# A change to a kernel

A Trainium2 kernel in raw Bass. Each change is traced through the code before it is run; then its result is given, and at the end why.

## The inputs

The reference program's inputs, by name, type and shape:

~~~text
x: float32 [64, 128, 256]
ctx_768: float32 [64, 128, 192]
L0_xattn_Wq: float32 [256, 1024]
L0_xattn_Wkv: float32 [192, 2048]
L0_xattn_Wproj: float32 [1024, 256]
L0_xattn_bproj: float32 [256]
L0_ffn_gate_w: float32 [8, 256]
L0_ffn_expert_w: float32 [8, 256, 256]
L0_ffn_expert_b: float32 [8, 256]
L0_ffn_combine_w: float32 [256, 256]
~~~

## The kernel

This version passes the check below. Parts that the changes do not touch are left out, as marked.

~~~python
from contextlib import ExitStack
import concourse.bass as bass
from concourse import mybir
P = 128
F32 = mybir.dt.float32
F32R = mybir.dt.float32r
U32 = mybir.dt.uint32
I32 = mybir.dt.int32
ALU = mybir.AluOpType
ACT = mybir.ActivationFunctionType
AX_X = mybir.AxisListType.X
HALF = 64
HEAD_PAIRS = 8
# ... lines 14 to 20 stand in the diff
    1: [("value", 2, 0)],
    2: [("value", 3, 0)],
    3: [("turn_x1", 0, -1)],
    4: [("gate", 0, -1), ("turn_x", 0, 1)],
# ... lines 25 to 31 left out
def wait(eng, sem, count):
    if count > 0:
        eng.wait_ge(sem, count)
class Plan:
    def __init__(self, pairs):
        assert sum(CHUNKS) == pairs
        self.ends = [sum(CHUNKS[:c + 1]) for c in range(len(CHUNKS))]
# ... lines 39 to 56 stand in the diff
            mid, late = [], []
            for kind, k, off in ATTENTION_JOBS.get(u, []):
                if 0 <= i + off < pairs:
# ... lines 60 to 75 stand in the diff
        n = self.place[kind, k] - BANKS
        return self.order[n] if n >= 0 else None
def xattn_moe_kernel(nc, x, ctxT, wq, wkv, wkv_rest, wproj, bproj, gateT, expertT, expert_b, combineT, out):
    pairs = x.shape[0] // (2 * P)
    C = x.shape[1]
    D = wq.shape[1]
# ... lines 82 to 91 stand in the diff
    x1_pairs = x1_kept.rearrange("(j t p) c -> j p t c", t=2, p=P)
    sorted_x = nc.dram_tensor("sorted_x", [ROWS, C], F32, kind="Internal").ap()
    sorted_y = [nc.dram_tensor(f"sorted_y{c}", [n * P, C], F32, kind="Internal").ap() for c, n in enumerate(plan.blocks)]
    expert_table = nc.dram_tensor("expert_table", [REGIONS * P, 4 * C], F32, kind="Internal").ap()
    bias_table = nc.dram_tensor("bias_table", [REGIONS * 2, C], F32, kind="Internal").ap()
    with ExitStack() as stack:
        def sb(name, shape, dt=F32):
            return stack.enter_context(nc.sbuf_tensor(name, shape, dt))
        def sem(name):
            return stack.enter_context(nc.semaphore(name))
        def hilo(name, shape):
            return [sb(name + "_hi", shape, F32R), sb(name + "_lo", shape, F32R)]
# ... lines 104 to 113 left out
        ones_s = sb("ones_s", [P, P], F32R)
        minus_half = sb("minus_half", [P, 2])
        eps = sb("eps", [P, 2])
        expert_no = sb("expert_no", [P, REGIONS])
# ... lines 118 to 127 stand in the diff
        x_raw = sb("x_raw", [P, 2, C])
        c_raw = sb("c_raw", [P, 2, N2])
# ... lines 130 to 142 stand in the diff
        before_f = gate_s[:, 0:P]
        w_block = [sb(f"w_block{r}", [P, 4, C], F32R) for r in range(RING)]
        b_block = [sb(f"b_block{r}", [P, C], F32R) for r in range(RING)]
        xbT = [hilo(f"xbT{b}", [P, 2, P]) for b in range(2)]
        mT_s = hilo("mT_s", [P, 2, N2])
        stage = sb("stage", [P, 4, 2 * D])
        flat_stage = stage[:, :, :].rearrange("p a n -> p (a n)")
        taken = [0]
        def carve(n, rows):
            at = taken[0]
            taken[0] = at + rows * n
            assert taken[0] <= 8 * D
            piece = flat_stage[:, at:at + rows * n]
            return piece if rows == 1 else piece.rearrange("p (r n) -> p r n", r=rows)
# ... lines 157 to 166 stand in the diff
        stats = [sb(f"stats{n}", [P, 2, 6]) for n in (1, 2)]
        mv = [sb(f"mv{n}", [P, 2, 2]) for n in (1, 2)]
        var_eps = [sb(f"var_eps{n}", [P, 2]) for n in (1, 2)]
        rstd = [sb(f"rstd{n}", [P, 2]) for n in (1, 2)]
        neg_max = [sb(f"neg_max{b}", [P, 4]) for b in range(2)]
        sums = [sb(f"sums{b}", [P, 4]) for b in range(2)]
# ... lines 173 to 187 left out
        row_of = sb("row_of", [P, 4, 4], U32)
        y_row_of = sb("y_row_of", [P, pairs, 4], U32)
        filled = sb("filled", [P, REGIONS])
        begun = sb("begun", [P, REGIONS])
        rounded = [sb(f"rounded{n}", [P, REGIONS]) for n in range(3)]
        rows_new = sb("rows_new", [P, REGIONS])
        rows_to = sb("rows_to", [P, REGIONS])
        rows_from = sb("rows_from", [P, REGIONS])
        inside = [sb(f"inside{n}", [P, REGIONS]) for n in range(2)]
# ... lines 197 to 204 stand in the diff
        pT_ps = stack.enter_context(nc.psum_tensor("pT_ps", [P, 512], F32))
        o_ps = stack.enter_context(nc.psum_tensor("o_ps", [P, 512], F32))
        proj_ps = stack.enter_context(nc.psum_tensor("proj_ps", [P, 512], F32))
        gen_ps = [stack.enter_context(nc.psum_tensor(f"gen_ps{b}", [P, 512], F32)) for b in range(BANKS)]
        x_in, c_in, xres_in, gate_in, bias_in, ebias_in = (
            sem(n) for n in ("x_in", "c_in", "xres_in", "gate_in", "bias_in", "ebias_in"))
# ... lines 211 to 217 stand in the diff
            sem(n) for n in ("dump_cleared", "cleared", "clear_ready", "zero_ready"))
        x_block_in = [sem(f"x_block_in{r}") for r in range(RING)]
        w_block_in = [sem(f"w_block_in{r}") for r in range(RING)]
        b_block_in = [sem(f"b_block_in{r}") for r in range(RING)]
        y_stored = [sem(f"y_stored{r}") for r in range(RING)]
        gathered = [sem(f"gathered{b}") for b in range(2)]
        x1_back_in = [sem(f"x1_back_in{b}") for b in range(2)]
        out_stored = [sem(f"out_stored{b}") for b in range(2)]
        const_a, const_b, zeroed, const_r, const_c = (
            sem(n) for n in ("const_a", "const_b", "zeroed", "const_r", "const_c"))
        w_hi, w_lo_dve, w_lo_pool, gate_w_ready, ebias_hi, ebias_lo = (
            sem(n) for n in ("w_hi", "w_lo_dve", "w_lo_pool", "gate_w_ready", "ebias_hi", "ebias_lo"))
        qk_made, s_made, pT_made, o_made, proj_made = (
# ... lines 231 to 241 stand in the diff
            sem(n) for n in ("top_done", "route_step", "top_w_done", "hot_done", "rows_done", "blocks_done"))
        ctx_rest = sem("ctx_rest")
        ctx_lo, probs_done, xb_done, weighted, mixed_done = (
            sem(n) for n in ("ctx_lo", "probs_done", "xb_done", "weighted", "mixed_done"))
        eps_done = [sem(f"eps_done{n}") for n in (1, 2)]
        rstd_done = [sem(f"rstd_done{n}") for n in (1, 2)]
        block = stack.enter_context(nc.Block())
        def exists(j):
            return 0 <= j < pairs
# ... lines 251 to 253 left out
        def blocks_in_ring(r, n):
            return (n - r + RING - 1) // RING
        WEIGHTS = [
# ... lines 257 to 265 left out
        SPLIT = [
# ... lines 267 to 275 left out
        QSCALE = float(HALF) ** -0.5
        @block.sync
        def _(sp):
            def load_x(j):
                wait(sp, made["turn_x"], j)
                sp.dma_start(x_raw[:, :, :], x_pairs[j]).then_inc(x_in, 16)
            def load_ctx(j):
                wait(sp, ctx_hi, j)
# ... lines 284 to 289 stand in the diff
                of, to = WEIGHTS[n]
                sp.dma_start(to, of).then_inc(w_in[n], 16)
            def keep_expert(e):
                sp.wait_ge(w_lo_pool, 2 + e)
                of = w_block[e % RING][:, :, :].bitcast(F32).rearrange("p a n -> p (a n)")
                sp.dma_start(expert_table[e * P:(e + 1) * P, :], of).then_inc(table_stored[e % RING], 16)
                if e == E - 1:
                    sp.dma_start(expert_table[E * P:(E + 1) * P, :], of).then_inc(table_stored[e % RING], 16)
# ... lines 298 to 337 left out
            sp.dma_start(bias_raw[:, :], expert_b.rearrange("(e c) -> e c", c=C)).then_inc(ebias_in, 16)
            for n in range(4, 7):
                load_weights(n)
# ... lines 341 to 355 stand in the diff
                if i == 0:
# ... lines 357 to 379 stand in the diff
        @block.tensor
        def _(pe):
            def products(out_ap, terms, start=True, stop=True, skip=False):
                for n, (l, r) in enumerate(terms):
                    mm = pe.matmul(out_ap, l, r, start=start and n == 0, stop=stop and n == len(terms) - 1,
                                   skip_group_check=skip)
                return mm
            def three(lhs, rhs, pick_l, pick_r):
                return [(pick_l(lhs[a]), pick_r(rhs[b])) for a, b in ((0, 0), (0, 1), (1, 0))]
            def queries_keys(j, p):
# ... lines 390 to 395 left out
                cols = slice(p * P, (p + 1) * P)
                terms = []
                for a in range(2):
                    terms += three(wq_s, xT[j % 2], lambda w: w[:, a, cols], lambda y: y[:, a, :])
                products(qk_ps[:, 0:N2], terms)
                hi, lo = cT[j % 2]
                products(qk_ps[:, N2:2 * N2], [
                    (wkv0_s[0][:, cols], hi[:, 0, :]), (wkv0_s[0][:, cols], lo[:, :]), (wkv0_s[1][:, cols], hi[:, 0, :]),
# ... lines 404 to 414 stand in the diff
                wait(pe, pT_lo, j * HEAD_PAIRS + p)
                for k in range(4):
                    mm = pe.transpose(pT_ps[:, k * P:(k + 1) * P], probs[p % 2][:, k, :], ident[:, :])
                mm.then_inc(pT_made, 1)
            def attend(j, p):
# ... lines 420 to 426 stand in the diff
                mm.then_inc(o_made, 1)
            def project(j, p):
                pe.wait_ge(o_lo, j * HEAD_PAIRS + p + 1)
                if p == 0:
                    wait(pe, x1_done, j)
                    if j == 0:
                        pe.wait_ge(w_lo_pool, 1)
                for t in range(2):
                    mm = products(proj_ps[:, t * C:(t + 1) * C], three(
# ... lines 436 to 554 left out
        def _(act):
            def split_hi(sem_in, count, pieces, done):
                act.wait_ge(sem_in, count)
                for to, of in pieces:
                    last = act.copy(to, of)
                last.then_inc(done, 1)
            def weight_hi(n):
                raw, hi, _ = SPLIT[n]
# ... lines 563 to 571 left out
                act.activation(hi, raw, ACT.Copy, scale=QSCALE if n == 0 else 1.0).then_inc(w_hi, 1)
            def keys_values_ctx(j):
                act.wait_ge(c_in, (j + 1) * 16)
                wait(act, made["value"], 4 * (j - 2) + 4)
                wait(act, qk_made, (j - 2) * HEAD_PAIRS + 8)
                act.copy(cT[j % 2][0][:, :, :], c_raw[:, :, :]).then_inc(ctx_hi, 1)
            def exps(j, p):
# ... lines 579 to 607 stand in the diff
                bank = gen_ps[plan.bank("expert", n)]
                act.activation(th[n % 2], bank[:, 0:C], ACT.Tanh, scale=0.5).then_inc(tanh_done, 1)
            def general(s):
                for kind, n in plan.jobs_at[s, "mid"]:
                    bank = gen_ps[plan.bank(kind, n)]
# ... lines 613 to 616 left out
                    elif kind == "turn_x":
                        wait(act, qk_made, (n - 2) * HEAD_PAIRS + 8)
                        to = xT[n % 2][0][:, :, :].rearrange("p a n -> p (a n)")
                        split_hi(made[kind], n + 1, [(to, bank[:, :])], hi_of[kind])
                    elif kind == "turn_x1":
                        wait(act, made["gate"], n)
                        to = x1T[0][:, :, :].rearrange("p a n -> p (a n)")
# ... lines 624 to 677 left out
        def _(dve):
            def split_lo(hi_sem, count, pieces, done):
                dve.wait_ge(hi_sem, count)
                for lo, of, hi in pieces:
                    last = dve.tensor_tensor(lo, of, hi.bitcast(F32), ALU.subtract)
                last.then_inc(done, 1)
            def weight_lo(n):
                dve.wait_ge(w_hi, n + 1)
                raw, hi, lo = SPLIT[n]
# ... lines 687 to 689 left out
                else:
                    rows = HALF if n == 2 else P
                    dve.tensor_tensor(lo[0:rows, :], raw[0:rows, :], hi[0:rows, :].bitcast(F32),
                                      ALU.subtract).then_inc(w_lo_dve, 1)
            def norm_stats(n, src):
                for t in range(2):
                    dve.bn_stats(stats[n][:, t, :], src[:, t, :]).then_inc(bn_done[n], 1)
            def stats_ready(j, n):
                dve.wait_ge(bn_done[n], 2 * j + 2)
                wait(dve, (xn_done, xn2_done)[n], j)
# ... lines 700 to 711 stand in the diff
                dve.tensor_tensor(rest, c_raw[HALF:P, 1, :], rest.bitcast(F32), ALU.subtract).then_inc(ctx_rest, 1)
            def row_max(j, p):
                n = j * HEAD_PAIRS + p
                dve.wait_ge(s_made, n + 1)
                wait(dve, exp_done, n - 1)
                dve.tensor_reduce(neg_max[p % 2][:, :], s_ps[:, :].rearrange("p (k n) -> p k n", k=4), AX_X,
                                  ALU.max, negate=True).then_inc(max_done, 1)
            def inverse(j, p):
# ... lines 720 to 740 stand in the diff
                bank = gen_ps[plan.bank("expert", n)]
                dve.scalar_tensor_tensor(out=y_block[n % RING], in0=th[n % 2], scalar=1.0, in1=bank[:, 0:C],
                                         op0=ALU.add, op1=ALU.mult).then_inc(drained["expert"], 1)
# ... lines 744 to 757 stand in the diff
                parts = bank[:, 0:N2].rearrange("p (t n) -> p t n", t=2)[:, :, 0:2 * E]
                for t in range(2):
                    last = dve.tensor_reduce(logits[:, t, :], parts[:, t, :].rearrange("p (h e) -> p e h", h=2),
                                             AX_X, ALU.add)
                last.then_inc(drained["turn_gate"], 1)
            steps_made = [0]
            def link(ins):
                steps_made[0] += 1
                ins.then_inc(route_step, 1)
                dve.wait_ge(route_step, steps_made[0])
            def route_top(j):
                dve.wait_ge(drained["turn_gate"], j + 1)
                wait(dve, gate_exp_done, j)
                for t in range(2):
                    last = dve.max(top8[:, t, :], logits[:, t, :])
# ... lines 773 to 810 left out
            def list_blocks(c, j):
# ... lines 812 to 824 left out
                link(dve.tensor_reduce(block_at[:, :], picked[:, :, :], AX_X, ALU.add))
                dve.tensor_tensor(blocks[:, c, :], block_at[:, :], block_row[:, :], ALU.add).then_inc(blocks_done, 1)
                end, n = plan.ends[c], 4 * CHUNKS[c]
                rows = row_f[:, end - CHUNKS[c]:end, :].rearrange("p j k -> p (j k)")
                link(dve.tensor_tensor(shift[:, :], rows_from[:, 0:E], begun[:, 0:E], ALU.subtract))
                link(dve.tensor_tensor(shifts[:, 0:n, :], chosen[:, 0:n, :],
                                       shift[:, :].unsqueeze(1).broadcast_to([P, n, E]), ALU.mult))
# ... lines 832 to 844 stand in the diff
                    bank = gen_ps[plan.bank(kind, n)]
                    if kind == "value":
                        c, t = n % 4 // 2, n % 2
                        cols = slice(c * 512, (c + 1) * 512)
                        split_lo(hi_of[kind], n + 1, [(v_s[1][:, t, cols], bank[:, :], v_s[0][:, t, cols])],
                                 drained[kind])
                    elif kind in ("turn_x", "turn_x1", "turn_mixed"):
                        hi, lo = (y[:, :, :].rearrange("p a n -> p (a n)") for y in
                                  {"turn_x": xT[n % 2], "turn_x1": x1T, "turn_mixed": mT_s}[kind])
                        split_lo(hi_of[kind], n + 1, [(lo, bank[:, :], hi)], drained[kind])
                    elif kind == "turn_block":
                        hi, lo = (y[:, :, :].rearrange("p a n -> p (a n)") for y in xbT[n % 2])
# ... lines 857 to 867 left out
            for e in range(REGIONS):
                dve.memset(expert_no[:, e:e + 1], float(e))
                dve.memset(choices[:, 1, e:e + 1], float(e))
                dve.memset(begun[:, e:e + 1], float(e * REGION))
                dve.memset(filled[:, e:e + 1], float(e * REGION + (2 * P * P if e == E else 0)))
            dve.memset(zeros[:, :], 0.0)
            dve.memset(block_row[:, 1:2], 0.0)
            dve.memset(wkvr_s[1][HALF:P, :].bitcast(F32), 0.0).then_inc(const_a, 1)
# ... lines 876 to 895 stand in the diff
                    route_top(i - 1)
                if u == 0 and before:
                    pT(i - 1, 7)
                if u > 0 and now:
# ... lines 900 to 913 stand in the diff
                    stats_ready(i - 1, 1)
                if u == 4 and nxt:
# ... lines 916 to 923 stand in the diff
                    norm_merge(1)
                if u < 6 and now:
                    qk(i, u + 2)
                if u >= 6 and nxt:
                    qk(i + 1, u - 6)
                if u == 6 and before:
# ... lines 930 to 942 left out
        def _(pool):
            def weight_lo(n):
                pool.wait_ge(w_hi, n + 1)
                raw, hi, lo = SPLIT[n]
                pool.tensor_tensor(lo, raw, hi.bitcast(F32), ALU.subtract).then_inc(w_lo_pool, 1)
            def split_ctx_lo(j):
                pool.wait_ge(ctx_hi, j + 1)
                hi, lo = cT[j % 2]
                pool.tensor_tensor(lo[:, :], c_raw[:, 0, :], hi[:, 0, :].bitcast(F32),
                                   ALU.subtract).then_inc(ctx_lo, 1)
            def rsqrt(j, n):
                pool.wait_ge(mv_done[n], 2 * j + 2)
                wait(pool, rstd_done[n], j)
                pool.tensor_tensor(var_eps[n][:, :], mv[n][:, :, 1], eps[:, :], ALU.add).then_inc(eps_done[n], 1)
                pool.wait_ge(eps_done[n], j + 1)
                pool.tensor_tensor(rstd[n][:, :], var_eps[n][:, :], minus_half[:, :], ALU.pow).then_inc(rstd_done[n], 1)
            def normalise_probs(j, p):
                pool.wait_ge(inv_done, j * HEAD_PAIRS + p + 1)
                b = p % 2
# ... lines 962 to 967 stand in the diff
                pool.wait_ge(xres_in, (j + 1) * 16)
# ... lines 969 to 1001 stand in the diff
                y = got[m % 2]
                pool.tensor_tensor(y, y, top_w[:, m, :].unsqueeze(2).broadcast_to([P, 4, C]),
                                   ALU.mult).then_inc(weighted, 1)
                pool.wait_ge(weighted, m + 1)
# ... lines 1006 to 1013 stand in the diff
            pool.memset(eps[:, :], EPS)
            pool.memset(minus_half[:, :], -0.5).then_inc(zeroed, 2)
            pool.memset(ident[:, :], 0.0).then_inc(const_b, 1)
            pool.wait_ge(const_b, 1)
            pool.affine_select(out=ident[:, :], in_=ident[:, :], compare_op=ALU.not_equal, fill=1.0, base=0,
# ... lines 1019 to 1047 stand in the diff
                    add_proj_bias(i)
                if i == -1 and u == 4:
                    weight_lo(BY_VECTOR)
                if i == 0:
# ... lines 1052 to 1054 left out
def kernel(x, ctx_768, L0_xattn_Wq, L0_xattn_Wkv, L0_xattn_Wproj, L0_xattn_bproj, L0_ffn_gate_w,
# ... lines 1056 to 1060 left out
    B, S, C = x.shape
# ... lines 1062 to 1080 left out
    args = [nc.dram_tensor(k, v.shape, mybir.dt.from_np(v.dtype), kind="ExternalInput").ap() for k, v in arrays.items()]
    args.append(nc.dram_tensor("out_dram", (B * S, C), F32, kind="ExternalOutput").ap())
    xattn_moe_kernel(nc, *args)
    got = run_bass_kernel_spmd(nc, [arrays], core_ids=[0]).results[0]["out_dram"]
    return got.reshape(B, S, C)
~~~

## The check

Each version is built for the chip and then run in the instruction-level simulator with its race detector on. The run must end, and the outputs must be finite and agree with the reference within bounds. A version can fail by a data race, a semaphore race, a deadlock, NaN or inf, wrong values, a read of memory that it has not written, or a refusal by the build. The simulator fills memory that was never written with NaN and refuses most reads of bytes that still belong to an earlier tile. The race detector takes semaphore waits and drains, with what follows from them, as order. Queue order serves between TensorE's matmuls and transposes, except in the row-tile case below; on another engine it does not order a compute instruction's write after an earlier compute instruction's read, whatever the distance. It also counts as data races, when nothing orders them, two engines on one PSUM bank and 32-partition quadrant, reads included; two matmuls from different row tiles of one tiling mode into one bank and quadrant; and two Pool instructions in which different Q7 cores both read or both write the same 16 partitions, the cores being counted from each operand's start partition. A wait on an engine's compute instruction covers its earlier compute instructions. Most reads of SBUF or PSUM bytes last written under another tensor's name are refused, padding included.

## Change 1, to the kernel above

~~~diff
--- before.py
+++ after.py
@@ -14,7 +14,7 @@
 SLOTS = HEAD_PAIRS
 EPS = 1e-5
 ROUND = 8388608.0
-CHUNKS = (10, 9, 8, 5)
+CHUNKS = (8, 8, 7, 6, 3)
 RING = 3
 BANKS = 3
 ATTENTION_JOBS = {
@@ -39,18 +39,22 @@
         self.blocks = [4 * n + 7 for n in CHUNKS]
         self.first = [sum(self.blocks[:c]) for c in range(len(CHUNKS))]
         self.chunk_of = [c for c, n in enumerate(CHUNKS) for _ in range(n)]
-        self.turn, self.gather = {}, {}
+        self.turn, self.gather, self.mix = {}, {}, {}
         at = free = 0
         for c, end in enumerate(self.ends):
-            at = max(at, SLOTS * (end + 1) + 4)
+            at = max(at, SLOTS * (end + 1) + 6)
             for b in range(self.blocks[c]):
                 self.turn[at] = (c, b, self.first[c] + b)
                 at += 1
             free = max(free, at + 4)
             for m in range(end - CHUNKS[c], end):
-                self.gather[free] = m
-                free += 2
-        self.last = max(max(self.turn) + 4, max(self.gather) + 6)
+                for k in range(4):
+                    while len(self.gather.get(free, [])) >= self.room(free, pairs):
+                        free += 1
+                    self.gather.setdefault(free, []).append((m, k))
+                self.mix[max(free + 2, max(self.mix, default=0) + 2)] = m
+                free += 1
+        self.last = max(max(self.turn) + 4, max(self.mix) + 4)
         self.jobs_at, order = {}, []
         for s in range(-SLOTS, self.last + 1):
             i, u = s // SLOTS, s % SLOTS
@@ -60,16 +64,19 @@
                     mid.append((kind, (i + off) * per(kind) + k))
             if s in self.turn:
                 mid.append(("turn_block", self.turn[s][2]))
-            if s - 3 in self.gather:
-                mid.append(("turn_mixed", self.gather[s - 3]))
+            if s - 1 in self.mix:
+                mid.append(("turn_mixed", self.mix[s - 1]))
             if s - 1 in self.turn:
                 late.append(("expert", self.turn[s - 1][2]))
-            if s - 4 in self.gather:
-                late.append(("combine", self.gather[s - 4]))
+            if s - 2 in self.mix:
+                late.append(("combine", self.mix[s - 2]))
             self.jobs_at[s, "mid"], self.jobs_at[s, "late"] = mid, late
             order += mid + late
         self.place = {job: n for n, job in enumerate(order)}
         self.order = order
+    def room(self, s, pairs):
+        i, u = s // SLOTS, s % SLOTS
+        return 4 if i > pairs + 1 else 1 if u < 4 else 2
     def bank(self, kind, k):
         return self.place[kind, k] % BANKS
     def before_in_bank(self, kind, k):
@@ -82,10 +89,9 @@
     E = gateT.shape[1]
     N2 = 2 * P
     plan = Plan(pairs)
-    REGION = x.shape[0] + P * len(CHUNKS)
+    REGION = x.shape[0] + P * (len(CHUNKS) + 1)
     REGIONS = E + 1
     ROWS = REGIONS * REGION
-    UNKEPT_FROM = max(plan.blocks)
     x_pairs = x.rearrange("(j t p) c -> j p t c", t=2, p=P)
     out_pairs = out.rearrange("(j t p) c -> j p t c", t=2, p=P)
     x1_kept = nc.dram_tensor("x1_kept", [pairs * 2 * P, C], F32, kind="Internal").ap()
@@ -118,10 +124,6 @@
         zeros = sb("zeros", [P, REGIONS])
         block_row_i = sb("block_row_i", [P, 1], I32)
         block_row = sb("block_row", [P, 2])
-        lane_i = sb("lane_i", [P, 1], I32)
-        lane = sb("lane", [P, 1])
-        unkept_i = sb("unkept_i", [P, E], I32)
-        unkept = sb("unkept", [P, E])
         zero_rows = sb("zero_rows", [P, C])
         bias_raw = sb("bias_raw", [E, C])
         bias_s = hilo("bias_s", [E, C])
@@ -130,13 +132,12 @@
         xT = [hilo(f"xT{b}", [P, 2, N2]) for b in range(2)]
         cT = [(sb(f"cT{b}_hi", [P, 2, N2], F32R), sb(f"cT{b}_lo", [P, N2], F32R)) for b in range(2)]
         v_s = hilo("v_s", [P, 2, D])
-        q_s = [hilo(f"q_s{b}", [P, N2]) for b in range(2)]
-        k_s = [hilo(f"k_s{b}", [P, 2, N2]) for b in range(2)]
+        qk_s = [sb(f"qk_s{b}", [P, 2, 2 * N2], F32R) for b in range(2)]
+        k_s = [sb(f"k_s{b}", [P, 2, 2, N2], F32R) for b in range(2)]
         probs = [sb(f"probs{b}", [P, 4, P]) for b in range(2)]
         pT_s = hilo("pT_s", [P, 4 * P])
         o_s = [hilo(f"o_s{b}", [P, 2, P]) for b in range(2)]
-        x1 = [sb(f"x1_{b}", [P, 2, C]) for b in range(2)]
-        xb = sb("xb", [P, 2, C])
+        x1 = sb("x1", [P, 2, C])
         xn2 = [sb(f"xn2_{b}", [P, 2, C]) for b in range(2)]
         x1T = hilo("x1T", [P, 2, N2])
         gate_s = sb("gate_s", [P, N2])
@@ -157,10 +158,12 @@
         got = [carve(C, 4) for _ in range(2)]
         x1_back = [carve(2 * C, 1) for _ in range(2)]
         mixed = [carve(C, 2) for _ in range(2)]
-        outb = [carve(2 * C, 1) for _ in range(2)]
         x_block = [carve(C, 1) for _ in range(RING)]
         y_block = [carve(C, 1) for _ in range(RING)]
         th = [carve(C, 1) for _ in range(2)]
+        assert taken[0] == 6 * D
+        o_full = carve(P, 2)
+        xb = carve(C, 2)
         chosen = carve(E, 4 * max(CHUNKS))
         shifts = carve(E, 4 * max(CHUNKS))
         y_row = carve(4 * max(CHUNKS), 1)
@@ -197,8 +200,7 @@
         choices = sb("choices", [P, 2, REGIONS])
         picked = sb("picked", [P, 2, REGIONS])
         block_at = sb("block_at", [P, 2])
-        after = [sb(f"after{n}", [P, E]) for n in range(3)]
-        clear_at = sb("clear_at", [P, len(CHUNKS), E], U32)
+        clear_at = sb("clear_at", [P, len(CHUNKS), E], I32)
         blocks = sb("blocks", [P, len(CHUNKS), 2], I32)
         qk_ps = stack.enter_context(nc.psum_tensor("qk_ps", [P, 512], F32))
         s_ps = stack.enter_context(nc.psum_tensor("s_ps", [P, 512], F32))
@@ -211,7 +213,8 @@
         w_in = [sem(f"w_in{n}") for n in range(7)]
         table_stored = [sem(f"table_stored{r}") for r in range(RING)]
         bias_stored = sem("bias_stored")
-        x1_saved = [sem(f"x1_saved{b}") for b in range(2)]
+        x1_saved = sem("x1_saved")
+        k_in = [sem(f"k_in{b}") for b in range(2)]
         scattered = [sem(f"scattered{b}") for b in range(2)]
         y_rows_done = sem("y_rows_done")
         dump_cleared, cleared, clear_ready, zero_ready = (
@@ -231,11 +234,12 @@
             sem(n) for n in ("qk_made", "s_made", "pT_made", "o_made", "proj_made"))
         made = {k: sem("made_" + k) for k in KINDS}
         drained = {k: sem("drained_" + k) for k in KINDS}
-        qk_hi, exp_done, pT_hi, o_hi, ctx_hi, tanh_done, gate_exp_done = (
-            sem(n) for n in ("qk_hi", "exp_done", "pT_hi", "o_hi", "ctx_hi", "tanh_done", "gate_exp_done"))
+        qk_hi, exp_done, pT_hi, o_out, ctx_hi, tanh_done, gate_exp_done = (
+            sem(n) for n in ("qk_hi", "exp_done", "pT_hi", "o_out", "ctx_hi", "tanh_done", "gate_exp_done"))
         hi_of = {k: sem("hi_" + k) for k in ("value", "turn_x", "turn_x1", "turn_block", "turn_mixed")}
-        qk_lo, max_done, inv_done, pT_lo, o_lo, x1_done, xn_done, xn2_done = (
-            sem(n) for n in ("qk_lo", "max_done", "inv_done", "pT_lo", "o_lo", "x1_done", "xn_done", "xn2_done"))
+        qk_lo, max_done, sums_done, inv_done, pT_lo, x1_done = (
+            sem(n) for n in ("qk_lo", "max_done", "sums_done", "inv_done", "pT_lo", "x1_done"))
+        o_hi, o_lo, xn_done, xn2_done = (sem(n) for n in ("o_hi", "o_lo", "xn_done", "xn2_done"))
         bn_done = [sem(f"bn_done{n}") for n in (1, 2)]
         mv_done = [sem(f"mv_done{n}") for n in (1, 2)]
         top_done, route_step, top_w_done, hot_done, rows_done, blocks_done = (
@@ -284,6 +288,21 @@
                 wait(sp, ctx_lo, j)
                 wait(sp, ctx_rest, j)
                 sp.dma_start(c_raw[:, :, :], ctxT[j].rearrange("p (a n) -> p a n", a=2)).then_inc(c_in, 16)
+            def spread_keys(j, p):
+                n = j * HEAD_PAIRS + p
+                sp.wait_ge(qk_lo, n + 1)
+                wait(sp, s_made, n - 1)
+                if n < 2:
+                    sp.wait_ge(zeroed, 2)
+                for h in range(2):
+                    rows = slice(h * HALF, (h + 1) * HALF)
+                    sp.dma_start(k_s[p % 2][rows, :, h, :].bitcast(F32),
+                                 qk_s[p % 2][rows, :, N2:].bitcast(F32)).then_inc(k_in[p % 2], 16)
+            def clear_after(c):
+                sp.wait_ge(clear_ready, c + 1)
+                for e in range(E):
+                    row = sp.value_load(clear_at[0:1, c, e:e + 1], min_val=0, max_val=ROWS - P)
+                    sp.dma_start(sorted_x[bass.ds(row, P), :], zero_rows[:, :]).then_inc(cleared, 16)
             def load_weights(n):
                 if n >= 4:
                     sp.wait_ge(w_lo_dve, n - 3)
@@ -341,15 +360,21 @@
             load_ctx(1)
             load_x(1)
             sp.wait_ge(zero_ready, 1)
-            sp.dma_start(sorted_x[E * REGION:E * REGION + UNKEPT_FROM * P, :].rearrange("(b p) c -> p b c", p=P),
-                         zero_rows[:, :].unsqueeze(1).broadcast_to([P, UNKEPT_FROM, C])).then_inc(dump_cleared, 16)
+            sp.dma_start(sorted_x[E * REGION:E * REGION + max(plan.blocks) * P, :].rearrange("(b p) c -> p b c", p=P),
+                         zero_rows[:, :].unsqueeze(1).broadcast_to([P, max(plan.blocks), C])).then_inc(dump_cleared, 16)
             for s, i, u in slots():
                 if u == 3 and exists(i):
                     wait(sp, x1_done, i)
-                    sp.dma_start(xb[:, :, :], x_pairs[i]).then_inc(xres_in, 16)
+                    if i == 0:
+                        sp.wait_ge(w_lo_pool, 1)
+                    sp.dma_start(xb, x_pairs[i]).then_inc(xres_in, 16)
                 if u == 3 and exists(i - 1):
                     sp.wait_ge(x1_done, i)
-                    sp.dma_start(x1_pairs[i - 1], x1[(i - 1) % 2][:, :, :]).then_inc(x1_saved[(i - 1) % 2], 16)
+                    sp.dma_start(x1_pairs[i - 1], x1[:, :, :]).then_inc(x1_saved, 16)
+                if exists(i) and u + 1 < SLOTS:
+                    spread_keys(i, u + 1)
+                if exists(i + 1) and u + 1 == SLOTS:
+                    spread_keys(i + 1, 0)
                 if u == 5 and i >= 0 and exists(i + 2):
                     load_ctx(i + 2)
                     load_x(i + 2)
@@ -357,23 +382,22 @@
                     keep_expert(u)
                     if u == SLOTS - 1:
                         keep_bias()
+                if u == 0 and i - 1 in plan.ends:
+                    clear_after(plan.ends.index(i - 1))
                 if s - 2 in plan.turn:
                     store_block(*plan.turn[s - 2])
                 if s + 2 in plan.turn:
                     load_block(*plan.turn[s + 2])
-                if s - 2 in plan.gather:
-                    m = plan.gather[s - 2]
-                    if m < 2:
-                        sp.wait_ge(x1_saved[m], 16)
-                    else:
-                        sp.wait_ge(drained["combine"], m - 1)
-                    sp.wait_ge(x1_saved[m % 2], 16 * (m // 2 + 1))
+                if s in plan.mix:
+                    m = plan.mix[s]
+                    sp.wait_ge(x1_saved, 16 * (m + 1))
+                    wait(sp, out_stored[m % 2], 16 * (m // 2))
                     sp.dma_start(x1_back[m % 2].rearrange("p (t c) -> p t c", t=2),
                                  x1_pairs[m]).then_inc(x1_back_in[m % 2], 16)
-                if s - 5 in plan.gather:
-                    m = plan.gather[s - 5]
+                if s - 3 in plan.mix:
+                    m = plan.mix[s - 3]
                     sp.wait_ge(drained["combine"], m + 1)
-                    sp.dma_start(out_pairs[m], outb[m % 2].rearrange("p (t c) -> p t c", t=2)).then_inc(
+                    sp.dma_start(out_pairs[m], x1_back[m % 2].rearrange("p (t c) -> p t c", t=2)).then_inc(
                         out_stored[m % 2], 16)
             for b in range(2):
                 sp.wait_ge(out_stored[b], 16 * (pairs // 2))
@@ -404,11 +428,12 @@
                     (wkvr_s[0][:, cols], hi[:, 1, :]), (wkvr_s[1][:, cols], hi[:, 1, :]),
                 ]).then_inc(qk_made, 1)
             def scores(j, p):
-                pe.wait_ge(qk_lo, j * HEAD_PAIRS + p + 1)
+                pe.wait_ge(k_in[p % 2], 32 * ((j * HEAD_PAIRS + p) // 2 + 1))
                 wait(pe, exp_done, j * HEAD_PAIRS + p)
                 for t in range(2):
-                    mm = products(s_ps[:, t * N2:(t + 1) * N2], three(
-                        q_s[p % 2], k_s[p % 2], lambda q: q[:, t * P:(t + 1) * P], lambda k: k[:, t, :]))
+                    mm = products(s_ps[:, t * N2:(t + 1) * N2].rearrange("p (h n) -> p h n", h=2), three(
+                        (0, 1), (0, 1), lambda part: qk_s[p % 2][:, part, t * P:(t + 1) * P],
+                        lambda part: k_s[p % 2][:, part, :, t * P:(t + 1) * P]))
                 mm.then_inc(s_made, 1)
             def turn_probs(j, p):
                 pe.wait_ge(probs_done, j * HEAD_PAIRS + p + 1)
@@ -420,7 +445,7 @@
                 pe.wait_ge(pT_lo, j * HEAD_PAIRS + p + 1)
                 if p % 4 == 0:
                     pe.wait_ge(drained["value"], 4 * j + 2 * (p // 4) + 2)
-                wait(pe, o_lo, j * HEAD_PAIRS + p)
+                wait(pe, o_out, j * HEAD_PAIRS + p)
                 for t in range(2):
                     mm = products(o_ps[:, t * N2:(t + 1) * N2], three(
                         v_s, pT_s, lambda v: v[:, t, p * P:(p + 1) * P], lambda q: q[:, t * N2:(t + 1) * N2]))
@@ -579,29 +604,26 @@
                 n = j * HEAD_PAIRS + p
                 act.wait_ge(max_done, n + 1)
                 wait(act, pT_made, n - 1)
-                wait(act, inv_done, n - 1)
                 for k in range(4):
                     last = act.activation(probs[p % 2][:, k, :], s_ps[:, k * P:(k + 1) * P], ACT.Exp,
-                                          bias=neg_max[p % 2][:, k:k + 1], accum_out=sums[p % 2][:, k:k + 1])
+                                          bias=neg_max[p % 2][:, k:k + 1])
                 last.then_inc(exp_done, 1)
             def qk(j, p):
                 n = j * HEAD_PAIRS + p
                 wait(act, s_made, n - 1)
-                bank, kh = qk_ps, k_s[p % 2][0]
-                split_hi(qk_made, n + 1, [
-                    (q_s[p % 2][0][:, :], bank[:, 0:N2]),
-                    (kh[0:HALF, :, 0:P], bank[0:HALF, N2:].rearrange("p (t n) -> p t n", t=2)),
-                    (kh[HALF:P, :, P:N2], bank[HALF:P, N2:].rearrange("p (t n) -> p t n", t=2))], qk_hi)
+                split_hi(qk_made, n + 1, [(qk_s[p % 2][:, 0, :], qk_ps[:, :])], qk_hi)
             def pT(j, p):
                 n = j * HEAD_PAIRS + p
                 wait(act, o_made, n)
                 split_hi(pT_made, n + 1, [(pT_s[0][:, :], pT_ps[:, :])], pT_hi)
             def attended(j, p):
                 n = j * HEAD_PAIRS + p
-                wait(act, proj_made, n - 1)
-                bank, oh = o_ps[:, :].rearrange("p (t n) -> p t n", t=2), o_s[p % 2][0]
-                split_hi(o_made, n + 1, [
-                    (oh[0:HALF, :, :], bank[0:HALF, :, 0:P]), (oh[HALF:P, :, :], bank[HALF:P, :, P:N2])], o_hi)
+                wait(act, o_lo, n)
+                if n == 0:
+                    act.wait_ge(w_lo_pool, 1)
+                bank = o_ps[:, :].rearrange("p (t n) -> p t n", t=2)
+                split_hi(o_made, n + 1, [(o_full[0:HALF, :, :], bank[0:HALF, :, 0:P]),
+                                         (o_full[HALF:P, :, :], bank[HALF:P, :, P:N2])], o_out)
             def tanh(n):
                 act.wait_ge(made["expert"], n + 1)
                 wait(act, drained["expert"], n - 1)
@@ -700,12 +722,6 @@
             def norm_merge(n):
                 for t in range(2):
                     dve.bn_aggr(mv[n][:, t, :], stats[n][:, t, :]).then_inc(mv_done[n], 1)
-            def normalise(j, n, src, to, done):
-                dve.wait_ge(rstd_done[n], j + 1)
-                for t in range(2):
-                    last = dve.tensor_scalar(to[:, t, :], src[:, t, :], mv[n][:, t, 0:1], rstd[n][:, t:t + 1],
-                                             ALU.subtract, ALU.mult)
-                last.then_inc(done, 1)
             def rest_lo(j):
                 dve.wait_ge(ctx_hi, j + 1)
                 rest = cT[j % 2][0][HALF:P, 1, :]
@@ -720,21 +736,14 @@
                 n = j * HEAD_PAIRS + p
                 dve.wait_ge(exp_done, n + 1)
                 wait(dve, probs_done, n - 1)
+                dve.tensor_reduce(sums[p % 2][:, :], probs[p % 2][:, :, :], AX_X, ALU.add).then_inc(sums_done, 1)
+                dve.wait_ge(sums_done, n + 1)
                 dve.reciprocal(inv_sums[p % 2][:, :], sums[p % 2][:, :]).then_inc(inv_done, 1)
             def qk(j, p):
-                bank, (kh, kl) = qk_ps, k_s[p % 2]
                 split_lo(qk_hi, j * HEAD_PAIRS + p + 1, [
-                    (q_s[p % 2][1][:, :], bank[:, 0:N2], q_s[p % 2][0][:, :]),
-                    (kl[0:HALF, :, 0:P], bank[0:HALF, N2:].rearrange("p (t n) -> p t n", t=2), kh[0:HALF, :, 0:P]),
-                    (kl[HALF:P, :, P:N2], bank[HALF:P, N2:].rearrange("p (t n) -> p t n", t=2), kh[HALF:P, :, P:N2])],
-                    qk_lo)
+                    (qk_s[p % 2][:, 1, :], qk_ps[:, :], qk_s[p % 2][:, 0, :])], qk_lo)
             def pT(j, p):
                 split_lo(pT_hi, j * HEAD_PAIRS + p + 1, [(pT_s[1][:, :], pT_ps[:, :], pT_s[0][:, :])], pT_lo)
-            def attended(j, p):
-                bank, (oh, ol) = o_ps[:, :].rearrange("p (t n) -> p t n", t=2), o_s[p % 2]
-                split_lo(o_hi, j * HEAD_PAIRS + p + 1, [
-                    (ol[0:HALF, :, :], bank[0:HALF, :, 0:P], oh[0:HALF, :, :]),
-                    (ol[HALF:P, :, :], bank[HALF:P, :, P:N2], oh[HALF:P, :, :])], o_lo)
             def expert_out(n):
                 dve.wait_ge(tanh_done, n + 1)
                 wait(dve, y_stored[n % RING], 16 * (n // RING))
@@ -744,14 +753,14 @@
             def combined(m):
                 dve.wait_ge(made["combine"], m + 1)
                 dve.wait_ge(x1_back_in[m % 2], 16 * (m // 2 + 1))
-                wait(dve, out_stored[m % 2], 16 * (m // 2))
-                dve.tensor_tensor(outb[m % 2], gen_ps[plan.bank("combine", m)][:, :], x1_back[m % 2],
+                dve.tensor_tensor(x1_back[m % 2], gen_ps[plan.bank("combine", m)][:, :], x1_back[m % 2],
                                   ALU.add).then_inc(drained["combine"], 1)
             def add_residual(j):
                 dve.wait_ge(proj_made, j * HEAD_PAIRS + 8)
                 dve.wait_ge(xb_done, j + 1)
-                wait(dve, x1_saved[j % 2], 16 * (j // 2))
-                flat_x1, flat_xb = (y[:, :, :].rearrange("p t c -> p (t c)") for y in (x1[j % 2], xb))
+                wait(dve, x1_saved, 16 * j)
+                wait(dve, xn2_done, j)
+                flat_x1, flat_xb = (y.rearrange("p t c -> p (t c)") for y in (x1[:, :, :], xb))
                 dve.tensor_tensor(flat_x1, proj_ps[:, :], flat_xb, ALU.add).then_inc(x1_done, 1)
             def gate_logits(j, bank):
                 dve.wait_ge(made["turn_gate"], j + 1)
@@ -832,13 +841,9 @@
                 link(dve.tensor_reduce(y_row[:, 0:n], shifts[:, 0:n, :], AX_X, ALU.add))
                 dve.tensor_tensor(y_row_of[:, end - CHUNKS[c]:end, :].rearrange("p j k -> p (j k)"), y_row[:, 0:n], rows,
                                   ALU.add).then_inc(y_rows_done, 1)
-                link(dve.tensor_scalar(after[0][:, :], filled[:, 0:E], lane[:, 0:1], None, ALU.add))
-                link(dve.tensor_tensor(after[1][:, :], rounded[2][:, 0:E], after[0][:, :], ALU.is_gt))
-                link(dve.tensor_tensor(after[2][:, :], after[0][:, :], unkept[:, :], ALU.subtract))
-                link(dve.tensor_tensor(after[0][:, :], after[2][:, :], after[1][:, :], ALU.mult))
-                link(dve.tensor_tensor(after[2][:, :], after[0][:, :], unkept[:, :], ALU.add))
-                dve.tensor_copy(clear_at[:, c, :], after[2][:, :]).then_inc(clear_ready, 1)
+                dve.tensor_copy(clear_at[:, c, :], filled[:, 0:E]).then_inc(clear_ready, 1)
                 dve.tensor_copy(begun[:, 0:E], rounded[2][:, 0:E])
+                dve.wait_ge(clear_ready, c + 1)
                 link(dve.tensor_copy(filled[:, 0:E], rounded[2][:, 0:E]))
             def general(s):
                 for kind, n in plan.jobs_at[s, "mid"]:
@@ -876,20 +881,10 @@
             dve.wait_ge(const_a, 1)
             dve.wait_ge(const_c, 2)
             dve.tensor_copy(block_row[:, 0:1], block_row_i[:, :])
-            dve.tensor_copy(lane[:, :], lane_i[:, :])
-            dve.tensor_copy(unkept[:, :], unkept_i[:, :])
             for s, i, u in slots():
                 now, before, nxt = exists(i), exists(i - 1), exists(i + 1)
                 if now:
                     row_max(i, u)
-                if u == 3 and before:
-                    wait(dve, made["turn_x1"], i - 1)
-                    wait(dve, scattered[(i - 1) % 2], 64 * ((i - 1) // 2))
-                    normalise(i - 1, 1, x1[(i - 1) % 2], xn2[(i - 1) % 2], xn2_done)
-                if u < 2 and before:
-                    attended(i - 1, 6 + u)
-                if u >= 2 and now:
-                    attended(i, u - 2)
                 if u == 2 and before:
                     add_residual(i - 1)
                 if u == 6 and before:
@@ -900,14 +895,14 @@
                     pT(i, u - 1)
                 if s - 2 in plan.turn:
                     expert_out(plan.turn[s - 2][2])
-                if s - 5 in plan.gather:
-                    combined(plan.gather[s - 5])
+                if s - 3 in plan.mix:
+                    combined(plan.mix[s - 3])
                 if u == 0 and nxt:
                     dve.wait_ge(x_in, (i + 2) * 16)
                     norm_stats(0, x_raw)
                 if u == 2 and before:
                     dve.wait_ge(x1_done, i)
-                    norm_stats(1, x1[(i - 1) % 2])
+                    norm_stats(1, x1)
                 if u == 0 and nxt:
                     stats_ready(i + 1, 0)
                 if u == 2 and before:
@@ -916,8 +911,6 @@
                     rest_lo(i + 1)
                 if now:
                     inverse(i, u)
-                if u == 3 and nxt:
-                    normalise(i + 1, 0, x_raw, x_raw, xn_done)
                 if u == 0 and nxt:
                     norm_merge(0)
                 if u == 2 and before:
@@ -962,6 +955,20 @@
                 pool.tensor_tensor(probs[b][:, :, :], probs[b][:, :, :],
                                    inv_sums[b][:, :].unsqueeze(2).broadcast_to([P, 4, P]),
                                    ALU.mult).then_inc(probs_done, 1)
+            def normalise(j, n, src, to, done):
+                pool.wait_ge(rstd_done[n], j + 1)
+                for t in range(2):
+                    last = pool.tensor_scalar(to[:, t, :], src[:, t, :], mv[n][:, t, 0:1], rstd[n][:, t:t + 1],
+                                              ALU.subtract, ALU.mult)
+                last.then_inc(done, 1)
+            def split_attended(j, p):
+                n = j * HEAD_PAIRS + p
+                hi, lo = o_s[p % 2]
+                pool.wait_ge(o_out, n + 1)
+                wait(pool, proj_made, n - 1)
+                pool.tensor_copy(hi[:, :, :], o_full).then_inc(o_hi, 1)
+                pool.wait_ge(o_hi, n + 1)
+                pool.tensor_tensor(lo[:, :, :], o_full, hi[:, :, :].bitcast(F32), ALU.subtract).then_inc(o_lo, 1)
             def add_proj_bias(j):
                 if j == 0:
                     pool.wait_ge(bias_in, 16)
@@ -969,33 +976,27 @@
                 for t in range(2):
                     last = pool.tensor_tensor(xb[:, t, :], xb[:, t, :], pbias[:, :], ALU.add)
                 last.then_inc(xb_done, 1)
-            def scatter(j):
-                pool.wait_ge(xn2_done, j + 1)
-                pool.wait_ge(rows_done, j + 1)
-                for k in range(4):
-                    pool.indirect_dma_start(
-                        out=sorted_x, out_offset=bass.IndirectOffsetOnAxis(ap=row_of[:, j % 4, k:k + 1], axis=0),
-                        in_=xn2[j % 2][:, k // 2, :], in_offset=None).then_inc(scattered[j % 2], 16)
-            def clear(c):
-                pool.wait_ge(clear_ready, c + 1)
-                pool.wait_ge(zero_ready, 1)
-                wait(pool, cleared, 16 * E * c)
-                for e in range(E):
-                    pool.indirect_dma_start(
-                        out=sorted_x, out_offset=bass.IndirectOffsetOnAxis(ap=clear_at[:, c, e:e + 1], axis=0),
-                        in_=zero_rows[:, :], in_offset=None).then_inc(cleared, 16)
-            def gather(m):
+            def scatter(j, k):
+                if k == 0:
+                    pool.wait_ge(xn2_done, j + 1)
+                    pool.wait_ge(rows_done, j + 1)
+                    if j in plan.ends:
+                        pool.wait_ge(cleared, 16 * E * (plan.ends.index(j) + 1))
+                pool.indirect_dma_start(
+                    out=sorted_x, out_offset=bass.IndirectOffsetOnAxis(ap=row_of[:, j % 4, k:k + 1], axis=0),
+                    in_=xn2[j % 2][:, k // 2, :], in_offset=None).then_inc(scattered[j % 2], 16)
+            def gather(m, k):
                 c = plan.chunk_of[m]
                 through = plan.first[c] + plan.blocks[c]
-                for r in range(RING):
-                    pool.wait_ge(y_stored[r], 16 * blocks_in_ring(r, through))
-                pool.wait_ge(y_rows_done, c + 1)
-                wait(pool, mixed_done, m - 1)
-                for k in range(4):
-                    pool.indirect_dma_start(
-                        out=got[m % 2][:, k, :], out_offset=None, in_=sorted_y[c],
-                        in_offset=bass.IndirectOffsetOnAxis(ap=y_row_of[:, m, k:k + 1], axis=0)).then_inc(
-                            gathered[m % 2], 16)
+                if k == 0:
+                    for r in range(RING):
+                        pool.wait_ge(y_stored[r], 16 * blocks_in_ring(r, through))
+                    pool.wait_ge(y_rows_done, c + 1)
+                    wait(pool, mixed_done, m - 1)
+                pool.indirect_dma_start(
+                    out=got[m % 2][:, k, :], out_offset=None, in_=sorted_y[c],
+                    in_offset=bass.IndirectOffsetOnAxis(ap=y_row_of[:, m, k:k + 1], axis=0)).then_inc(
+                        gathered[m % 2], 16)
             def mix(m):
                 pool.wait_ge(gathered[m % 2], 64 * (m // 2 + 1))
                 pool.wait_ge(top_w_done, m + 1)
@@ -1006,8 +1007,7 @@
                 wait(pool, made["turn_mixed"], m - 1)
                 pool.tensor_tensor(mixed[m % 2], y[:, 0:4:2, :], y[:, 1:4:2, :], ALU.add).then_inc(mixed_done, 1)
             for b in range(2):
-                for part in k_s[b]:
-                    pool.memset(part[:, :, :].bitcast(F32), 0.0)
+                pool.memset(k_s[b][:, :, :, :].bitcast(F32), 0.0)
             for r in range(RING):
                 pool.memset(b_block[r][:, :].bitcast(F32), 0.0)
             pool.memset(wgate[:, :, :].bitcast(F32), 0.0)
@@ -1019,29 +1019,35 @@
                                pattern=[[-1, P]], channel_multiplier=1).then_inc(const_b, 1)
             pool.memset(ones_s[:, :].bitcast(F32), 1.0).then_inc(const_r, 1)
             pool.memset(before_f, 1.0).then_inc(const_c, 1)
-            pool.iota(block_row_i[:, :], pattern=[[0, 1]], base=0, channel_multiplier=P)
-            pool.iota(unkept_i[:, :], pattern=[[P, E]], base=E * REGION + P * UNKEPT_FROM, channel_multiplier=1)
-            pool.iota(lane_i[:, :], pattern=[[0, 1]], base=0, channel_multiplier=1).then_inc(const_c, 1)
+            pool.iota(block_row_i[:, :], pattern=[[0, 1]], base=0, channel_multiplier=P).then_inc(const_c, 1)
             pool.memset(zero_rows[:, :], 0.0).then_inc(zero_ready, 1)
             pool.wait_ge(const_c, 2)
             pool.affine_select(out=before_f, in_=before_f, compare_op=ALU.is_gt, fill=0.0, base=0,
                                pattern=[[1, P]], channel_multiplier=-1).then_inc(const_b, 1)
             for s, i, u in slots():
                 now, before, nxt = exists(i), exists(i - 1), exists(i + 1)
+                if u < 2 and before:
+                    split_attended(i - 1, 6 + u)
+                if u >= 2 and now:
+                    split_attended(i, u - 2)
                 if u == 1 and nxt:
                     rsqrt(i + 1, 0)
+                if u == 2 and before:
+                    rsqrt(i - 1, 1)
+                if u == 3 and before:
+                    wait(pool, made["turn_x1"], i - 1)
+                    wait(pool, scattered[(i - 1) % 2], 64 * ((i - 1) // 2))
+                    normalise(i - 1, 1, x1, xn2[(i - 1) % 2], xn2_done)
+                if u == 2 and nxt:
+                    normalise(i + 1, 0, x_raw, x_raw, xn_done)
                 if now:
                     normalise_probs(i, u)
-                if u == 2 and before:
-                    rsqrt(i - 1, 1)
-                if s - 2 in plan.gather:
-                    mix(plan.gather[s - 2])
-                if s in plan.gather:
-                    gather(plan.gather[s])
-                if u == 0 and exists(i - 2):
-                    scatter(i - 2)
-                    if i - 1 in plan.ends:
-                        clear(plan.ends.index(i - 1))
+                if s in plan.mix:
+                    mix(plan.mix[s])
+                if u < 4 and exists(i - 2):
+                    scatter(i - 2, u)
+                for m, k in plan.gather.get(s, []):
+                    gather(m, k)
                 if u == 3 and nxt:
                     split_ctx_lo(i + 1)
                 if u == 5 and now:
~~~

### Trace

1. Hunks in order.
- CHUNKS (10,9,8,5) becomes (8,8,7,6,3).
- Plan: blocks start at 8*(end+1)+6; `gather` maps a slot to a list of (m,k); new `mix`; `room` gives gathers per slot.
- REGION gains 128 rows; UNKEPT_FROM, lane and unkept go.
- qk_s replaces q_s and k_s is reshaped; x1 becomes single; xb and o_full are carved from stage; outb goes.
- clear_at becomes I32; semaphores k_in, sums_done and o_out come in; x1_saved becomes single.
- SP gains spread_keys and clear_after, and x1_back/out follow `mix`.
- PE: scores read part-indexed operands; attend waits on o_out.
- ACT: exps loses accum_out; qk is one copy; attended writes o_full.
- DVE: normalise and attended leave; sums come from tensor_reduce; combined works in place.
- Pool: gains normalise and split_attended; scatter and gather run per k; clear leaves.

2. Stage carve. proj_ps[:, t*C:(t+1)*C] over 512 columns gives C=256; eight pairs of 128 columns give D=1024. got 2048, x1_back 1024, mixed 1024, x_block 768, y_block 768, th 512: total 6144 = 6*D, so the new assert holds. o_full takes 256 and xb 512. The `4*n+7` block count suggests E=8, which puts chosen and shifts at 256 each and y_row at 32: 7456 of 8192. The early users o_full and xb wait `w_lo_pool, 1` at pair 0. The WEIGHTS list that fixes what lies there is left out.

3. Scores. For each t the output is [P,2,128]; q is `qk_s[:, part, t*P:(t+1)*P]` and k is `k_s[:, part, :, t*P:(t+1)*P]`. spread_keys fills rows h*64..h*64+63 of plane h; the rest keeps the memset zero, guarded by `zeroed, 2` for n<2. Two DMAs of 16 make 32 per use, matching `32 * (n // 2 + 1)`. Is k_s overwritten while still read? `wait(sp, s_made, n - 1)` covers scores(n-2), the last reader of that parity. ACT's qk takes the same wait before rewriting qk_s, and scores(n-2) itself waited for the spread DMAs.

4. o_full. ACT waits o_lo n, so Pool has finished with pair step n-1; Pool waits o_out n+1 and proj_made n-1, so project(n-2) has read that o_s parity. The lo subtract waits on o_hi. PE attend waits o_out n before reusing o_ps. DVE no longer reads o_ps, so no wait is lost there.

5. Single x1. add_residual(j) waits x1_saved 16*j (the store has read it) and xn2_done j (Pool's normalise has read it). The bn_stats read by DVE is ordered through bn_done, mv_done, rstd_done and xn2_done.

6. Clears. Each writes 128 rows from filled[e], possibly into the next chunk's rows. Scatter of j=end, that chunk's first pair, waits `16 * E * (index + 1)`, so it lands after. The furthest row is 8192 + 4*127 + 128 within a region of 8192 + 768. Could chunk c+1's clears satisfy chunk c's wait? Pool passes that wait, then increments probs_done, which DVE waits on long before the next clear_ready. That orders them.

7. Plan by hand; pairs = sum(CHUNKS) = 32. ends = 8,16,23,29,32 and blocks = 39,39,35,31,19.
- c=0: turns 78..116, free 121.
- c=1: turns 142..180, free 185.
- c=2: turns 198..232, free 237.
- c=3: at = max(233, 8*30+6=246), turns 246..276, at 277, free = max(free, 281).
- c=4: turns 277..295, free 300.

8. Can a gather come before the mix it waits for, on the same Pool queue? gather(m,0) has `wait(pool, mixed_done, m - 1)`, which needs mix(0) to mix(m-2). Pool is in order, and each slot runs mix before gather. So mix(m-2) must have a slot no later than gather(m,0).

9. Middle trip, c=2: slot 237 is i=29, u=5, so room is 2. m=16 takes 237 and 238 and mixes at 240; m=17 takes 239 (two) and 240 and 241 (one each), and mixes at 243; m=18 starts at 242, after mix(16) at 240. With room 1 or 2 a pair uses at least two slots, while mixes need a spacing of two. That closes for the middle. Seven pairs of at most five slots each end by 272, so no mix backlog reaches 281.

10. Last trips, c=3: slot 281 is i=35, and `4 if i > pairs + 1` with 35 > 33 gives room 4. All four k of a pair share one slot, then `free += 1`. So gathers are m=23 at 281, 24 at 282, 25 at 283, 26 at 284, 27 at 285, 28 at 286. Mixes follow `max(free + 2, max(self.mix) + 2)`: 23 at 283, 24 at max(284, 285) = 285, 25 at 287, 26 at 289.

11. Test step 8 here. gather(25) at 283 needs mixed_done 24, and mix(23) runs first in slot 283: satisfied. gather(26) at 284 needs mixed_done 25, meaning mix(24); but mix(24) stands in slot 285, behind that wait on Pool. The only increment is `.then_inc(mixed_done, 1)` in mix, once per m, so the count is 24. Does another engine raise it? No printed line does. Is slot 284 reached? self.last is at least max(mix)+4, beyond 284. Pool therefore blocks for ever, and the DVE, PE and SP work on pair 24 follows.

12. Would c=4 alone have shown it? Gathers are at 300, 301, 302 with mix(29) at 302, ahead of gather(31) in that slot: three pairs fit. The six pairs of chunk 3 do not.

13. Remaining places. mix[m] loads x1_back after out_stored 16*(m//2) and x1_saved 16*(m+1), ordered. The sums tensor_reduce is followed by its sums_done wait. normalise on Pool writes xn2 after waiting on made["turn_x1"] and scattered.

14. Weighing: the printed waits of the earlier slots close, apart from what the left-out PE and ACT orders hide. The Pool self-wait at slot 284 follows from plan arithmetic alone and holds on every schedule. The forecast is a deadlock: Pool waits for mixed_done 25 ahead of its own mix(24).

Verdict before the run: it deadlocks (chance of passing: 4 in 100).

### Result

The version deadlocked.

~~~text
DeadlockException: Deadlock detected!
simulate(): machine quiescent with 15 timeline(s) still parked — deadlock:
  Core 0: PL waits for an instruction of its own.
  Core 0: PL is stuck at I-40524 (RegisterMove, just before kernel.py:996): mixed_done (Sem218) is 24 and must be >= 25. PL I-40540 (TensorTensor, kernel.py:1008) would add 1, but comes 11 instructions after this wait, on the same engine; 7 more instructions would add to it.
  Core 0: PE is stuck at I-24109 (Matmult, kernel.py:481): mixed_done (Sem218) is 24 and must be >= 25. PL I-40540 (TensorTensor, kernel.py:1008) would add 1, but comes 11 instructions after I-40524, where PL is stuck; 7 more instructions would add to it.
  Core 0: SP is stuck at I-8498 (TensorLoad, kernel.py:343): made_expert (Sem168) is 152 and must be >= 153. PE I-24123 (Matmult, kernel.py:408) would add 1, but comes
~~~

## Trying a fix

Step 11 found it, with steps 8 and 10: `mixed_done` at 24 against 25 is Pool's wait in `gather(26, 0)`, slot 284, ahead of `mix(24)` in slot 285. PE's later wait follows. A repair must make `Plan` start each gather no earlier than `mix(m-2)`.

~~~diff
--- before.py
+++ after.py
@@ -49,4 +49,5 @@
             free = max(free, at + 4)
             for m in range(end - CHUNKS[c], end):
+                free = max(free, max(self.mix, default=0) - 2)
                 for k in range(4):
                     while len(self.gather.get(free, [])) >= self.room(free, pairs):
~~~

Mixes are at least two slots apart, so the latest minus two is never before mix(m-2). Chunk 3 gathers move to 281, 282, 283, 285, 287, 289; mixes stay at 283 to 293 in steps of two, so bank order and the loads are unchanged. Chunk 4 still starts at 300. What remains is a fault in the tail, or wrong values, that the deadlock hid. Chance of passing: 82 in 100.

The patched version passed the check.

The run confirms that the patched `Plan` ends without deadlock or race and with right values; it was not run on a chip. The patch cures the fault. Only gathers 26, 27 and 28 start later, at 285, 287 and 289 instead of 284, 285 and 286; every mix keeps its slot. The printed code shows no second place to mend.

## Why change 1 failed

`gather` waits for mixed_done m-1, a count that only earlier calls of `mix` on the same Pool queue supply, so `Plan` has to place mix(m-2) no later than gather(m, 0). In the earlier kernel `free += 2`, with the mix two slots after its gather, kept that order.

A chip would hang too: the Trainium skill's PSUM page states that the GpSimdE queue is strict FIFO, and no printed line of another engine adds to `mixed_done`. Not run on a chip.

The trace in hindsight. The forecast was right. Steps 8, 10 and 11 decided it, and the slots of steps 7 and 12 hold when recounted. One count is false: step 1 says that REGION gains 128 rows, but `P * len(CHUNKS)` with four chunks becomes `P * (len(CHUNKS) + 1)` with five, so it gains 256, from 8192 + 512 to the 8192 + 768 that step 6 uses; this does not bear on the outcome. Step 2 took E=8 from the block count, and rested its pair-0 claim on a left-out weights list; neither bears on the outcome. The patched version carries the hunks of steps 3 to 6 unchanged and passes, so the simulator found no fault in them, though no run tested any of them alone.

To carry over. When a static schedule packs one stage more tightly than a later stage on the same in-order engine, run the slot arithmetic through the densest stretch. Check that each wait on a count that only that engine raises is met by instructions placed ahead of it there.
